# A change to a kernel

A Trainium2 kernel in raw Bass for eight cores. Each change is traced through the code before it is run; then its result is given, and at the end why.

## The inputs

From the reference program:

~~~python
kernel_name = 'mk_prb_d2_jaxref_1024_1f14f0'
~~~

The reference program's inputs, by name, type and shape, before any split over the cores:

~~~text
L0_attn_x: float32 [16, 2048, 1024]
L0_attn_Wq: float32 [1024, 1024]
L0_attn_Wk: float32 [1024, 1024]
L0_attn_Wv: float32 [1024, 1024]
L0_attn_Wg: float32 [1024, 1024]
L0_attn_bg: float32 [1024]
L0_attn_Wo: float32 [1024, 1024]
L0_ffn_W1: float32 [4096, 1024]
L0_ffn_b1: float32 [4096]
L0_ffn_W2: float32 [1024, 4096]
L0_ffn_b2: float32 [1024]
L1_attn_Wq: float32 [1024, 1024]
L1_attn_Wk: float32 [1024, 1024]
L1_attn_Wv: float32 [1024, 1024]
L1_attn_Wo: float32 [1024, 1024]
L1_attn_xsa_scale: float32 [1]
L1_ffn_W1: float32 [4096, 1024]
L1_ffn_b1: float32 [4096]
L1_ffn_W2: float32 [1024, 4096]
L1_ffn_b2: float32 [1024]
~~~

## The kernel

This version passes the check below. Parts that the changes do not touch are left out, as marked.

~~~python
import os
from contextlib import ExitStack
import numpy as np
import ml_dtypes
import concourse.bass as bass
import concourse.mybir as mybir
from concourse.bass_utils import run_bass_kernel_spmd
F32 = mybir.dt.float32
BF16 = mybir.dt.bfloat16
F8 = mybir.dt.float8e4
AF = mybir.ActivationFunctionType
ALU = mybir.AluOpType
# ... lines 13 to 15 left out
D = 1024
FF = 4096
P = 128
# ... lines 19 to 38 left out
def _consts():
    bf = ml_dtypes.bfloat16
    blk = np.zeros((P, P), dtype=np.float32)
# ... lines 42 to 54 left out
    def wait_ge(self, sem, val):
        if val <= 0 or self.met.get(sem.name, 0) >= val:
            return
        self.met[sem.name] = val
        self.e.wait_ge(sem, val)
class Turns:
    def __init__(self):
        self.at = {}
        self.used = 0
    def fill(self, key):
        self.at[key] = len(self.at)
# ... lines 66 to 86 left out
    B, S, Dm = x.shape
# ... lines 88 to 106 left out
def emit_all(nc, stack):
    K = Ctx()
    S = Sems()
    K.S = S
    K.stack = stack
    K.nc = nc
    K.pe, K.ve, K.se = Eng(nc.tensor), Eng(nc.vector), Eng(nc.scalar)
    K.sp, K.gp = Eng(nc.sync), Eng(nc.gpsimd)
    K.T0, K.T1 = Turns(), Turns()
    K.x_in = nc.dram_tensor("x_in", [2, 2048, D], F32, kind="ExternalInput")
    K.x_out = nc.dram_tensor("x_out", [2, 2048, D], F32, kind="ExternalOutput")
    K.W = {k: nc.dram_tensor(k, dev_shape(k, s), F32, kind="ExternalInput")
# ... lines 119 to 123 left out
    K.s_xn0 = nc.dram_tensor("s_xn0", [NT, P, D], BF16)
    K.s_of = nc.dram_tensor("s_of", [NT, P, D], BF16)
    K.s_xn1 = nc.dram_tensor("s_xn1", [NT, P, D], BF16)
    K.s_q1 = nc.dram_tensor("s_q1", [NT, P, D], BF16)
    K.s_x1 = nc.dram_tensor("s_x1", [NT, P, D], F32)
    K.s_x2 = nc.dram_tensor("s_x2", [NT, P, D], F32)
    K.s_w1t = [nc.dram_tensor(f"s_w1t{i}", [32, P, D], F8) for i in (0, 1)]
    K.s_w2t = [nc.dram_tensor(f"s_w2t{i}", [32, P, D], F8) for i in (0, 1)]
    K.s_wT = {k: nc.dram_tensor("s_" + k + "T", [8, P, D], BF16) for k in ATTN1}
    K.ps = stack.enter_context(nc.psum_tensor("ps", [P, 4096], F32))
    def sb(name, shape, dt):
        return stack.enter_context(nc.sbuf_tensor(name, shape, dt))
    def sem(name):
        return stack.enter_context(nc.semaphore(name))
    K.ident = sb("ident", [P, P], BF16)
    K.mask = sb("mask", [P, P], BF16)
    K.blk = sb("blk", [P, P], BF16)
    K.ones = sb("ones", [P, P], F32)
    K.onesb = sb("onesb", [P, 64], BF16)
    K.epsc = sb("epsc", [P, 1], F32)
    K.nbg = sb("nbg", [P, 8], F32)
    K.b1c0 = sb("b1c0", [P, 32], F32)
    K.sums = sb("sums", [P, 64], F32)
    K.psum2 = sb("psum2", [P, 2], F32)
    K.ws = [sb(f"ws{i}", [P, 2], F32) for i in (0, 1)]
    K.th = sb("th", [P, 2], F32)
    K.thn = sb("thn", [P, 2], F32)
    K.s1all = sb("s1all", [P, NT], F32)
    S.c_ld = sem("c_ld")
    S.ph = sem("ph")
    S.t0, S.t0e = sem("t0_full"), sem("t0_free")
    S.t1, S.t1e = sem("t1_full"), sem("t1_free")
    S.wl = [sem(f"wn_ld{i}") for i in range(6)]
    S.stg = [sem(f"stage_st{i}") for i in range(4)]
    S.p_abs = sem("prep_abs")
    S.p_sum = sem("prep_sum")
    S.p_tern = sem("prep_tern")
    K.phase = 0
    K.wl_val = {}
    K.wl_cnt = [0] * 5
    K.stg_base = [0] * 4
# ... lines 165 to 175 left out
    K.n_c = 7 * 16
    S.c_rdy = sem("c_rdy")
# ... lines 178 to 193 left out
    S = K.S
# ... lines 195 to 201 left out
def bank(K, b, n=1):
    return K.ps[:, b * 512:(b + n) * 512]
def t16(K, b, dt):
    return K.ps[:, b * 512:(b + 1) * 512].bitcast(dt)
# ... lines 206 to 208 left out
        mm = K.nc.tensor.matmul(bank(K, b0 + i), K.ones[0:1, :], row[:, i * 512:(i + 1) * 512],
                                start=True, stop=True)
# ... lines 211 to 213 left out
def by_tile(ap, t):
    return ap.rearrange("p (t j c) -> p t j c", t=t, j=8)
def prep_buffers(K, sk, tag, nw):
    nc = K.nc
    K.nw = nw
    K.wn = [sk.enter_context(nc.sbuf_tensor(f"wn{tag}{i}", [P, D], F32)) for i in range(nw)]
    K.below = [sk.enter_context(nc.sbuf_tensor(f"below{tag}{i}", [P, D], BF16)) for i in (0, 1)]
    K.tern = [sk.enter_context(nc.sbuf_tensor(f"tern{tag}{i}", [P, D], F8)) for i in range(4)]
def prep_load_wn(K, L, n):
    gp, S = K.gp, K.S
# ... lines 224 to 231 left out
    K.wl_val[(L, n)] = (s, K.wl_cnt[s] + 16)
# ... lines 233 to 245 left out
    ve, S, v = K.ve, K.S, K.nc.vector
# ... lines 247 to 259 left out
    ve, S, v = K.ve, K.S, K.nc.vector
# ... lines 261 to 268 left out
def prep_store(K, L, m):
    gp, S = K.gp, K.S
# ... lines 271 to 274 left out
def phase1(K):
    S, nc = K.S, K.nc
    with ExitStack() as sk:
        def sb(name, shape, dt):
            return sk.enter_context(nc.sbuf_tensor(name, shape, dt))
        def sem(name):
            return K.stack.enter_context(nc.semaphore(name))
        K.wproj = [sb("w" + c, [P, 8 * D], BF16) for c in "gvkq"]
        K.xt = [sb(f"xt{i}", [P, 2 * D], F32) for i in (0, 1)]
        K.xtok = [sb(f"xtok{i}", [P, D], BF16) for i in (0, 1)]
        K.xnb = [sb(f"xnb{i}", [P, 2 * D], BF16) for i in (0, 1)]
        K.kfm = [sb(f"kfm{i}", [P, 2 * D], BF16) for i in (0, 1)]
        K.qfm = [sb(f"qfm{i}", [P, 2 * D], BF16) for i in (0, 1)]
        K.vtok = [sb(f"vtok{i}", [P, 2 * D], BF16) for i in (0, 1)]
        K.ktok = [sb(f"ktok{i}", [P, 2 * D], BF16) for i in (0, 1)]
        K.G2 = [sb(f"G2{i}", [P, 2 * D], BF16) for i in (0, 1)]
        K.F = sb("F", [P, 2 * D], BF16)
        K.vtfm = sb("vtfm", [P, 2 * D], BF16)
        K.spg = [sb(f"spg{i}", [P, 512], F32) for i in (0, 1)]
        K.cs = [sb(f"cs{i}", [P, 513], F32) for i in (0, 1)]
        K.sm = [sb(f"sm{i}", [P, 4], F32) for i in (0, 1)]
        K.Tb = [sb(f"Tb{i}", [P, 16], F32) for i in (0, 1)]
        K.ees = sb("ees", [P, 16], F32)
        K.EE = [sb(f"EE{i}", [P, 16], F32) for i in (0, 1)]
        K.At = [sb(f"At{i}", [P, D], BF16) for i in (0, 1)]
        K.Wst = sb("Wst", [P, D], BF16)
        K.WT = sb("WT", [P, D], BF16)
        K.of = [sb(f"of{i}", [P, D], BF16) for i in (0, 1)]
        K.bn = sb("bn", [P, 24], F32)
        K.mv = sb("mv", [P, 4], F32)
        K.rl = sb("rl", [P, 2], F32)
        K.rstd = sb("rstd", [P, 2], F32)
        K.nb = sb("nb", [P, 2], F32)
        prep_buffers(K, sk, "a", 3)
        S.x_ld = [sem(f"x_ld{i}") for i in (0, 1)]
        S.xn_st = [sem(f"xn_st{i}") for i in (0, 1)]
        S.of_st = [sem(f"of_st{i}") for i in (0, 1)]
        S.wp_ld = [sem(f"wp_ld{i}") for i in range(4)]
        S.p_grp, S.a_h, S.v_h = sem("proj_done"), sem("proj_act"), sem("proj_ve")
        S.a_sp, S.v_cc, S.a_f = sem("softplus"), sem("gate_cc"), sem("gate_f")
        S.v_ee, S.a_ee = sem("ee_sum"), sem("ee_exp")
        S.v_st, S.a_rs, S.v_nb, S.a_xn = (sem("ln_stats"), sem("ln_rstd"),
                                          sem("ln_nb"), sem("ln_xn"))
        S.p_s, S.v_s = sem("score_done"), sem("score_mask")
        S.p_o, S.v_o = sem("out_done"), sem("out_gate")
        S.p_p, S.v_w = sem("state_done"), sem("state_decay")
        K.pcnt = {}
# ... lines 322 to 327 left out
        K.pcnt[(NB, 0)] = n
# ... lines 329 to 333 left out
        K.stg_base = [256] * 4
# ... lines 335 to 346 left out
def p1_pe(K):
    pe, S, t = K.pe, K.S, K.nc.tensor
    for it in range(-1, NB + 1):
        for g in range(16):
            if 0 <= it < NB:
# ... lines 352 to 355 left out
                xb = by_tile(K.xnb[it % 2], 2)
# ... lines 357 to 367 left out
            if it + 1 < NB and g in (5, 7):
# ... lines 369 to 372 left out
                ps = t16(K, 6, BF16)
# ... lines 374 to 377 left out
            if 0 <= it < NB and g in (9, 10, 13, 14):
# ... lines 379 to 381 left out
                if g < 12:
                    pe.wait_ge(S.v_h, 4 * (it + 1))
                    src = K.vtfm
                else:
                    pe.wait_ge(S.a_h, 12 * it + 8)
                    src = K.kfm[it % 2]
                ps = t16(K, 7, BF16)
# ... lines 389 to 394 left out
def p1_pe_chunk(K, b, c, r):
    pe, S, t = K.pe, K.S, K.nc.tensor
    ck = 2 * b + c
    kf, qf = K.kfm[b % 2], K.qfm[b % 2]
    if r in (0, 2):
# ... lines 400 to 403 left out
        for jj in range(4):
            col = (4 * h + jj) * 256 + c * P
            for par in (0, 1):
                rows = slice(par * 64, par * 64 + 64)
# ... lines 408 to 411 left out
    if r in (2, 4):
# ... lines 413 to 420 left out
        at = K.At[oh % 2]
        for jj in range(4):
            j = 4 * h + jj
            outs = [bank(K, 4)[par * 64:par * 64 + 64, jj * P:(jj + 1) * P] for par in (0, 1)]
# ... lines 425 to 451 left out
    if r == 6 and not p1_last(b, c):
# ... lines 453 to 455 left out
        ps = t16(K, 6, BF16)
# ... lines 457 to 460 left out
    S, g = K.S, K.nc.gpsimd
# ... lines 462 to 473 left out
    se, S, a = K.se, K.S, K.nc.scalar
# ... lines 475 to 541 left out
def p1_ve(K):
    ve, S, v = K.ve, K.S, K.nc.vector
# ... lines 544 to 547 left out
    for it in range(-1, NB + 1):
        lb = it + 1
        for g in range(16):
# ... lines 551 to 576 left out
            if lb < NB and g in (5, 7):
# ... lines 578 to 581 left out
                v.tensor_copy(K.xnb[lb % 2][:, tl * D:(tl + 1) * D],
                              t16(K, 6, BF16)).then_inc(S.t0e, 1)
# ... lines 584 to 590 left out
def p1_ve_gate(K, it, g):
    ve, S, v = K.ve, K.S, K.nc.vector
# ... lines 593 to 599 left out
    v.scalar_tensor_tensor(
# ... lines 601 to 603 left out
        ALU.mult, ALU.add).then_inc(S.v_cc, 1)
# ... lines 605 to 610 left out
def p1_ve_chunk(K, b, c, r):
    ve, S, v = K.ve, K.S, K.nc.vector
    ck = 2 * b + c
    if r in (0, 2):
# ... lines 615 to 617 left out
        v.tensor_tensor(K.At[sh % 2].ap().rearrange("p (h t) -> p h t", h=8),
                        bank(K, 2, 2).rearrange("p (h t) -> p h t", h=8),
                        K.mask.ap().unsqueeze(1).broadcast_to([P, 8, P]),
                        ALU.mult).then_inc(S.v_s, 1)
    if r in (2, 4):
# ... lines 623 to 628 left out
        v.tensor_tensor(K.of[ck % 2][:, h * 512:(h + 1) * 512].rearrange("p (j t) -> p j t", j=4),
                        bank(K, 4).rearrange("p (j t) -> p j t", j=4),
                        g2[:, 4 * h:4 * h + 4, c * P:(c + 1) * P],
                        ALU.mult).then_inc(S.v_o, 1)
    if r in (4, 5) and not p1_last(b, c):
# ... lines 634 to 637 left out
        v.tensor_tensor(K.Wst[:, h * 512:(h + 1) * 512].rearrange("p (j t) -> p j t", j=4),
                        bank(K, 5).rearrange("p (j t) -> p j t", j=4),
                        ee[:, 8 * c + 4 * h:8 * c + 4 * h + 4].unsqueeze(2).broadcast_to([P, 4, P]),
                        ALU.mult).then_inc(S.v_w, 1)
    if r == 6 and not p1_last(b, c):
        k = K.T0.take(("wt", b, c))
        ve.wait_ge(S.t0, k + 1)
        v.tensor_tensor(K.WT.ap().rearrange("p (j t) -> p j t", j=8),
                        t16(K, 6, BF16).rearrange("p (j t) -> p j t", j=8),
                        K.blk.ap().unsqueeze(1).broadcast_to([P, 8, P]),
                        ALU.mult).then_inc(S.t0e, 1)
def p1_sp(K):
    sp, S, s = K.sp, K.S, K.nc.sync
    x = K.x_in.ap().rearrange("b (n t p) d -> (b n) p t d", t=2, p=P)
    for it in range(-1, NB + 1):
# ... lines 653 to 662 left out
        if it + 1 < NB:
            n = it + 1
            sp.wait_ge(S.t0e, K.T0.at[("x", n, 1)] + 1)
# ... lines 666 to 675 left out
def phase2(K):
    S, nc = K.S, K.nc
    with ExitStack() as sk:
        def sb(name, shape, dt):
            return sk.enter_context(nc.sbuf_tensor(name, shape, dt))
        def sem(name):
            return K.stack.enter_context(nc.semaphore(name))
# ... lines 683 to 726 left out
def p2_pe(K):
    pe, S, t = K.pe, K.S, K.nc.tensor
    for n in range(NF + 1):
        for ft in range(32):
            h = 32 * n + ft
            if n < NF:
# ... lines 733 to 735 left out
                xb = by_tile(K.xnB[n % 2], 4)
# ... lines 737 to 741 left out
            if n >= 1 and ft >= 8 and ft % 6 in (2, 3) and ft < 28:
                tl = 4 * (n - 1) + (ft - 8) // 6
                if ft % 6 == 2:
# ... lines 745 to 747 left out
                    ps = t16(K, 6, BF16)
# ... lines 749 to 752 left out
                else:
# ... lines 754 to 756 left out
                    ps = t16(K, 7, BF16)
# ... lines 758 to 765 left out
        for tt in range(4):
            u = 4 * n + tt
            b0 = 2 + 2 * (u % 2)
# ... lines 769 to 785 left out
def p2_gp(K):
    S, gp, g = K.S, K.gp, K.nc.gpsimd
    g.dma_start(K.wo.ap().rearrange("p (j e) -> p j e", j=8),
                K.W["L0_attn_Wo"].ap().rearrange("(j p) e -> p j e", p=P)).then_inc(S.wo_ld, 16)
    for i in range(64):
        prep_load_wn(K, 1, i)
        if i % 2 == 0:
            k = i // 2
            g.dma_start(K.s_wT[ATTN1[k // 8]].ap()[k % 8],
                        K.W[ATTN1[k // 8]].ap()[k % 8]).then_inc(S.wT_cv, 16)
# ... lines 796 to 801 left out
    for i in range(4):
        gp.wait_ge(S.stg[i], K.stg_base[i] + 16 * 16)
    gp.wait_ge(S.wT_cv, 16 * 32)
def p2_se(K):
    se, S, a = K.se, K.S, K.nc.scalar
    for n in range(NF + 1):
        for ft in range(32):
# ... lines 809 to 818 left out
            if n >= 1 and ft >= 5 and ft < 29:
                if ft % 6 == 5 and ft < 24:
                    tl = 4 * (n - 1) + ft // 6
                    se.wait_ge(S.v_xc, tl + 1)
                    if tl >= 1:
                        se.wait_ge(S.t1, K.T1.at[("x1", tl - 1)] + 1)
                    a.activation(K.xn1[:], K.xc[:], AF.Identity,
                                 scale=K.rs2[:, tl % 4:tl % 4 + 1]).then_inc(S.a_x1, 1)
                if ft % 6 == 4 and ft >= 10:
# ... lines 828 to 831 left out
                    a.activation(K.xst[tl % 2][:], t16(K, 7, BF16), AF.Copy).then_inc(S.t1e, 1)
# ... lines 833 to 835 left out
def p2_ve(K):
    ve, S, v = K.ve, K.S, K.nc.vector
    mv = K.mv2.ap().rearrange("p (t s) -> p t s", t=4)
    for n in range(NF + 1):
        for ft in range(32):
            if n >= 1 and ft == 3:
                ve.wait_ge(S.a_sd, n)
                v.reciprocal(K.rs2[:], K.std[:])
                v.drain()
            if n >= 1 and ft % 6 == 4 and ft < 24:
# ... lines 846 to 855 left out
                v.tensor_scalar(K.qm[:, 1:2], K.qm[:, 0:1], rs, 1e-5, ALU.mult, ALU.max)
                v.drain()
                v.reciprocal(K.qm[:, 2:3], K.qm[:, 1:2])
                v.tensor_scalar_mul(K.s1all[:, tl:tl + 1], K.qm[:, 1:2], 1.0 / 127.0)
                v.drain()
                v.tensor_scalar(K.qm[:, 3:4], K.qm[:, 2:3], rs, 127.0, ALU.mult, ALU.mult)
                v.drain()
                if tl >= 1:
                    ve.wait_ge(S.t0, K.T0.at[("q", tl - 1)] + 1)
                ve.wait_ge(S.x1_st[i], 16 * n)
                v.tensor_scalar(K.xr[i][:], K.xc[:], K.qm[:, 3:4], RND, ALU.mult, ALU.add)
# ... lines 867 to 869 left out
            if n >= 1 and ft >= 9 and ft % 6 == 3 and ft < 28:
# ... lines 871 to 874 left out
                v.tensor_copy(K.qst[tl % 2][:], t16(K, 6, BF16)).then_inc(S.t0e, 1)
            if n < NF and ft >= 28:
                tt = ft - 28
                ve.wait_ge(S.xr_ld[tt], 16 * (n + 1))
                v.tensor_tensor(K.xr[tt][:], K.xr[tt][:], K.b2bc[:], ALU.add)
# ... lines 880 to 883 left out
        for tt in range(4):
            u = 4 * n + tt
            ve.wait_ge(S.p_f2, u + 1)
            v.drain()
            v.tensor_tensor(K.xr[tt][:], K.xr[tt][:], bank(K, 2 + 2 * (u % 2), 2),
                            ALU.add).then_inc(S.v_acc, 1)
            v.drain()
            for q in (0, 1):
                v.bn_stats(K.bn2[:, tt * 12 + q * 6:tt * 12 + (q + 1) * 6],
                           K.xr[tt][:, q * 512:(q + 1) * 512])
            v.drain()
            v.bn_aggr(mv[:, tt, :], K.bn2[:, tt * 12:(tt + 1) * 12])
            if n >= 4 and tt < 3:
                for i in range(4 if tt == 2 else 6):
                    prep_tern(K, 1, 16 * (n - 4) + 6 * tt + i)
        v.drain().then_inc(S.v_mv, 1)
def p2_sp(K):
    sp, S, s = K.sp, K.S, K.nc.sync
    x = K.x_in.ap().rearrange("b (t p) d -> (b t) p d", p=P)
    def load_w(dst, src, q, done):
        s.dma_start(dst[:, q * 4 * D:(q + 1) * 4 * D].rearrange("p (t c) -> p t c", t=4),
                    src.ap()[4 * q:4 * q + 4].rearrange("t p c -> p t c")).then_inc(done[q], 16)
# ... lines 906 to 909 left out
    s.dma_start(K.b2row[:], K.W["L0_ffn_b2"].ap().rearrange("(o f) -> o f", o=1)).then_inc(S.b2_ld, 16)
# ... lines 911 to 913 left out
    for n in range(NF + 1):
        for ft in range(32):
# ... lines 916 to 924 left out
            if n < NF and ft in (6, 12, 18, 24):
                tt = ft // 6 - 1
                sp.wait_ge(S.v_q, 4 * (n - 1) + tt + 1)
                sp.wait_ge(S.x1_st[tt], 16 * n)
                s.dma_start(K.xr[tt][:], x[4 * n + tt]).then_inc(S.xr_ld[tt], 16)
            if n >= 1 and ft >= 10 and ft < 30 and ft % 6 in (4, 5):
                tl = 4 * (n - 1) + (ft - 10) // 6
                if ft % 6 == 4:
                    sp.wait_ge(S.t0e, K.T0.at[("q", tl)] + 1)
                    s.dma_start(K.s_q1.ap()[tl], K.qst[tl % 2][:]).then_inc(S.q_st[tl % 2], 16)
                else:
                    sp.wait_ge(S.t1e, K.T1.at[("x1", tl)] + 1)
                    s.dma_start(K.s_xn1.ap()[tl], K.xst[tl % 2][:]).then_inc(S.xs_st[tl % 2], 16)
        if n == NF:
            break
        for tt in range(4):
            u = 4 * n + tt
            sp.wait_ge(S.v_acc, u + 1)
            s.dma_start(K.s_x1.ap()[u], K.xr[tt][:]).then_inc(S.x1_st[tt], 16)
    for i in range(4):
        sp.wait_ge(S.x1_st[i], 16 * NF)
# ... lines 946 to 1001 stand in the diff
        def sb(name, shape, dt):
# ... lines 1003 to 1025 stand in the diff
        K.xh = [sb(f"xh{i}_", [P, 512], F32) for i in range(NXH)]
        K.nxs = sb("nxs", [P, 1], F32)
        K.xsr = sb("xsr", [1, 1], F32)
        K.xeps = sb("xeps", [P, 1], F32)
        S.wk_ld = [sem(f"wk_ld{i}") for i in (0, 1)]
# ... lines 1031 to 1037 stand in the diff
        S.v_od, S.v_pr, S.v_at = sem("o_copied"), sem("o_prod"), sem("attn_done")
        S.xh_ld = [sem(f"xh_ld{i}") for i in range(NXH)]
        S.x2_st = [sem(f"x2_st{i}") for i in range(NXH)]
        p3_plan(K)
        p3_pe(K)
# ... lines 1043 to 1051 stand in the diff
    t.matmul(bank(K, 5)[:, 0:1], K.ones[0:1, :], K.xsr[:], start=True,
             stop=True).then_inc(S.p_nx, 1)
    pe.wait_ge(S.v_nx, 1)
# ... lines 1055 to 1102 stand in the diff
    f = K.F[g]
    bk = 6 + f % 2
# ... lines 1105 to 1147 stand in the diff
    p3_se_norm(K, 0)
    for i in range(NS):
        se.wait_ge(S.p_qk, i + 1)
        if i >= NP:
            se.wait_ge(S.p_av, i - NP + 1)
        a.activation(K.Pr[i % NP][:], bank(K, 2 * (i % 2), 2), AF.Exp,
                     bias=-14.0, scale=0.125).then_inc(S.a_ex, 1)
        if i % 256 == 64 * 3 + 46 and i < 768:
            p3_se_norm(K, i // 256 + 1)
def p3_se_norm(K, half):
    se, S, a = K.se, K.S, K.nc.scalar
    se.wait_ge(S.v_ssq, 16 * (half + 1))
    a.activation(K.lsq[:], K.ssq[:], AF.Ln, bias=K.xeps[:])
    a.drain()
    se.wait_ge(S.v_ut, 8 * half)
    a.activation(K.rsv[:], K.lsq[:], AF.Exp, scale=-0.5).then_inc(S.a_rsv, 1)
# ... lines 1164 to 1169 stand in the diff
    for g in K.pro:
        p3_ve_take(K, g)
# ... lines 1172 to 1187 stand in the diff
    half, pp = divmod(u, 4)
# ... lines 1189 to 1198 stand in the diff
    u, qc = divmod(m, 4)
    ve.wait_ge(S.p_av, 16 * (m + 1))
# ... lines 1201 to 1208 stand in the diff
    f = K.F[g]
    ps = bank(K, 6 + f % 2)
    ve.wait_ge(S.p_f, f + 1)
    if kind in "KQ":
        ve.wait_ge(S.p_qk, 64 * (u - 1))
        dst = (K.kT if kind == "K" else K.qT)[u % 2]
        v.tensor_copy(dst[:, n * 512:(n + 1) * 512], ps).then_inc(S.v_fe, 1)
# ... lines 1216 to 1236 stand in the diff
                      t16(K, 6 + f % 2, BF16)).then_inc(S.v_fe, 1)
    elif kind == "W":
        k = 32 * u + n
        ve.wait_ge(S.xh_ld[k % NXH], 16 * (k // NXH + 1))
# ... lines 1241 to 1259 stand in the diff
    def load_wv(half):
        s.dma_start(K.wvT.ap().rearrange("p (i c) -> p i c", i=4),
                    K.s_wT["L1_attn_Wv"].ap()[4 * (half % 2):4 * (half % 2) + 4]
                    .rearrange("i p c -> p i c")).then_inc(S.wv_ld, 16)
    s.dma_start(K.xsr[:], K.W["L1_attn_xsa_scale"].ap().rearrange("(o f) -> o f", o=1)
                ).then_inc(S.nx_ld, 16)
    load_x(0)
    load_wv(0)
    for n in (1, 2, 3):
        load_x(n)
    load_kq(0)
    load_kq(1)
# ... lines 1272 to 1290 stand in the diff
        if kind == "W":
            p3_sp_half(K, 32 * u + n, True)
            if 32 * u + n + NXH < 64:
# ... lines 1294 to 1299 stand in the diff
    cols = slice(hf * 512, (hf + 1) * 512)
    if out:
        sp.wait_ge(S.v_fe, K.F[("W", k // 32, k % 32)] + 1)
        s.dma_start(K.s_x2.ap()[tl][:, cols], K.xh[k % NXH][:]).then_inc(S.x2_st[k % NXH], 16)
    else:
        sp.wait_ge(S.x2_st[k % NXH], 16 * (k // NXH))
        s.dma_start(K.xh[k % NXH][:], K.s_x1.ap()[tl][:, cols]).then_inc(S.xh_ld[k % NXH], 16)
def phase4(K):
    S, nc = K.S, K.nc
    with ExitStack() as sk:
        def sb(name, shape, dt):
            return sk.enter_context(nc.sbuf_tensor(name, shape, dt))
        def sem(name):
            return K.stack.enter_context(nc.semaphore(name))
        K.u1 = sb("u1", [P, 32 * D], F8)
        K.u2 = sb("u2", [P, 32 * D], F8)
        K.q1 = [sb(f"q1{i}", [P, D], BF16) for i in range(3)]
        K.x2 = [sb(f"x2{i}", [P, D], F32) for i in range(3)]
        K.h4 = [sb(f"h4{i}", [P, FF], BF16) for i in (0, 1)]
        K.q2 = sb("q2", [P, FF], BF16)
# ... lines 1320 to 1346 left out
def p4_pe(K):
    pe, S, t = K.pe, K.S, K.nc.tensor
    w1 = K.u1.ap().rearrange("p (i j r) -> p i j r", i=32, j=8)
    for it in range(NT + 1):
        for fc in range(8):
            n = 8 * it + fc
            if it < NT:
# ... lines 1354 to 1356 left out
                for j in range(8):
                    mm = t.matmul(bank(K, n % 2).rearrange("p (a b) -> p a b", a=4),
# ... lines 1359 to 1361 left out
            if it >= 1 and fc % 2 == 1:
# ... lines 1363 to 1365 left out
                if q % 2 == 0:
                    k = K.T0.fill(("h", it - 1, q))
                    pe.wait_ge(S.t0e, k)
                    ps = t16(K, 6, BF16)
                else:
                    k = K.T1.fill(("h", it - 1, q))
                    pe.wait_ge(S.t1e, k)
                    ps = t16(K, 7, BF16)
                for j in range(8):
                    mm = t.transpose(ps[:, j * P:(j + 1) * P],
                                     hh[:, (8 * q + j) * P:(8 * q + j + 1) * P], K.ident[:])
                mm.then_inc(S.t0 if q % 2 == 0 else S.t1, 1)
        if it >= 1:
            u = it - 1
            pe.wait_ge(S.v_o4, u - 1)
            b0 = 2 + 2 * (u % 2)
            for ft in range(32):
                q = ft // 8
                pe.wait_ge(S.t1e if q % 2 else S.t0e,
                           (K.T1 if q % 2 else K.T0).at[("h", u, q)] + 1)
                pe.wait_ge(S.w2_ld[ft // 4], 32)
                for hf in (0, 1):
                    mm = t.matmul(bank(K, b0 + hf), K.q2[:, ft * P:(ft + 1) * P],
                                  K.u2[:, ft * D + hf * 512:ft * D + (hf + 1) * 512],
                                  start=ft == 0, stop=ft == 31)
            mm.then_inc(S.p_o4, 1)
def p4_se(K):
    se, S, a = K.se, K.S, K.nc.scalar
    for it in range(NT + 1):
        for fc in range(8):
            n = 8 * it + fc
            if it < NT:
                se.wait_ge(S.v_z, n + 1)
                if it >= 2:
                    se.wait_ge(S.t0, K.T0.at[("h", it - 2, 2)] + 1)
                    se.wait_ge(S.t1, K.T1.at[("h", it - 2, 3)] + 1)
                a.activation(K.h4[it % 2][:, fc * 512:(fc + 1) * 512], K.z[n % 2][:],
                             AF.Gelu).then_inc(S.a_g4, 1)
            if it >= 1 and fc in (3, 7):
# ... lines 1405 to 1407 left out
                a.activation(K.q2[:, q * D:(q + 1) * D], t16(K, 7, BF16),
                             AF.Copy).then_inc(S.t1e, 1)
def p4_ve(K):
# ... lines 1411 to 1413 left out
    for it in range(NT + 1):
# ... lines 1415 to 1417 left out
        for fc in range(8):
            n = 8 * it + fc
            if it < NT:
                ve.wait_ge(S.p_g4, n + 1)
                ve.wait_ge(S.a_g4, n - 1)
                v.scalar_tensor_tensor(K.z[n % 2][:], bank(K, n % 2), K.s1w[:, it:it + 1],
                                       K.b1bc[:, fc * 512:(fc + 1) * 512],
                                       ALU.mult, ALU.add).then_inc(S.v_z, 1)
                if fc >= 1:
                    p4_ve_max(K, it, fc - 1)
            if it >= 1 and fc in (1, 5):
# ... lines 1429 to 1431 left out
                v.tensor_copy(K.q2[:, q * D:(q + 1) * D], t16(K, 6, BF16)).then_inc(S.t0e, 1)
        if it < NT:
# ... lines 1434 to 1444 left out
            for q in range(4):
                cols = slice(q * D, (q + 1) * D)
# ... lines 1447 to 1450 left out
        if it >= 1:
            u = it - 1
            ve.wait_ge(S.p_o4, u + 1)
            b0 = 2 + 2 * (u % 2)
            v.scalar_tensor_tensor(K.x2[u % 3][:], bank(K, b0, 2), K.s2[u % 2][:],
                                   K.x2[u % 3][:], ALU.mult, ALU.add).then_inc(S.v_o4, 1)
# ... lines 1457 to 1460 left out
def p4_sp(K):
    sp, S, s = K.sp, K.S, K.nc.sync
    xo = K.x_out.ap().rearrange("b (t p) d -> (b t) p d", p=P)
    def load_u(dst, src, q, done):
        s.dma_start(dst[:, q * 4 * D:(q + 1) * 4 * D].rearrange("p (t c) -> p t c", t=4),
                    src.ap()[4 * q:4 * q + 4].rearrange("t p c -> p t c")).then_inc(done[q], 16)
# ... lines 1467 to 1490 left out
~~~

## The check

Each version is built for the chip and then run in the instruction-level simulator with its race detector on. The run must end, and the outputs must be finite and agree with the reference within bounds. A version can fail by a data race, a semaphore race, a deadlock, NaN or inf, wrong values, a read of memory that it has not written, or a refusal by the build. The simulator fills memory that was never written with NaN and refuses most reads of bytes that still belong to an earlier tile.

## Change 1, to the kernel above

~~~diff
--- before.py
+++ after.py
@@ -946,56 +946,43 @@
     for i in (0, 1):
         sp.wait_ge(S.q_st[i], 16 * NT // 2)
         sp.wait_ge(S.xs_st[i], 16 * NT // 2)
-LAG = 2
-NP = 6
+NP = 7
 NU = 16
 NS = NU * 64
 NXH = 4
+NAT = 9
 def p3_plan(K):
-    K.wins = []
-    for m in range(64):
-        K.wins.append([])
+    K.slots = [[] for m in range(256)]
+    K.pro = [("V", 0, t) for t in range(16)] + [(c, 0, k) for k in range(4) for c in "KQ"]
+    K.tail = [("W", 1, t) for t in range(16, 24)] + [("D", 63, 0)]
+    K.tail += [("W", 1, t) for t in range(24, 32)]
     for u in range(NU):
-        b, p = divmod(u, 8)
-        g = [("U", u, 0), ("U", u, 1)]
-        if p in (2, 3, 6, 7) and u < 14:
-            half = (u + 2) // 4
-            g += [("V", half, 8 * (p % 2) + t) for t in range(8)]
+        p = u % 4
+        turns = [("U", u, 0), ("U", u, 1)]
+        values, outs, kq = [], [], []
+        if p >= 2 and u < 14:
+            values = [("V", (u + 2) // 4, 8 * (p - 2) + t) for t in range(8)]
         if u < 15:
-            g += [(c, u + 1, k) for k in range(4) for c in "KQ"]
+            kq = [(c, u + 1, k) for k in range(4) for c in "KQ"]
         if u in (8, 9):
-            g += [("W", 0, 16 * (u - 8) + t) for t in range(16)]
-        sizes = {2: (2, 0, 0, 0), 10: (3, 3, 3, 1), 18: (5, 5, 6, 2), 26: (7, 7, 7, 5)}[len(g)]
-        for c in range(4):
-            K.wins[4 * u + c], g = g[:sizes[c]], g[sizes[c]:]
-    K.wins[62] = [("W", 1, t) for t in range(8)]
-    K.wins[63] = [("W", 1, t) for t in range(8, 16)]
-    K.pro = [("V", 0, t) for t in range(16)] + [(c, 0, k) for k in range(4) for c in "KQ"]
-    K.F = {}
-    for g in K.pro:
-        K.F[g] = len(K.F)
-    for m in range(64):
-        if m >= 1:
-            K.F[("D", m - 1, 0)] = len(K.F)
-        for g in K.wins[m]:
-            K.F[g] = len(K.F)
-    K.F[("D", 63, 0)] = len(K.F)
-    K.tail = [("W", 1, t) for t in range(16, 32)]
-    for g in K.tail:
-        K.F[g] = len(K.F)
-def p3_pieces(K, i):
-    if i < 5:
-        return []
-    m, r = divmod(i - 5, 16)
-    if m > 63:
-        return []
-    if r == 0:
-        return [(("D", m - 1, 0), 0)] if m >= 1 else []
-    g = K.wins[m]
-    n = 8 * len(g)
-    span = 8 if m % 4 == 3 and len(g) <= 2 else 15
-    lo, hi = n * min(r - 1, span) // span, n * min(r, span) // span
-    return [(g[k // 8], k % 8) for k in range(lo, hi)]
+            outs = [("W", 0, 16 * (u - 8) + t) for t in range(16)]
+        if p == 3 or u == 9:
+            order = turns + values + outs + kq
+        else:
+            order = turns + kq + values + outs
+        pieces = [(g, j) for g in order for j in range(8)]
+        n = len(pieces)
+        for k in range(16):
+            K.slots[16 * u + k] += pieces[n * k // 16:n * (k + 1) // 16]
+    for k in range(8):
+        K.slots[248 + k] += [(("W", 1, 2 * k + t), j) for t in (0, 1) for j in range(8)]
+    for m in range(63):
+        K.slots[4 * m + 6].insert(0, (("D", m, 0), 7))
+    done = [g for g in K.pro]
+    for slot in K.slots:
+        done += [g for g, j in slot if j == 7]
+    done += K.tail
+    K.F = {g: f for f, g in enumerate(done)}
 def phase3(K):
     S, nc = K.S, K.nc
     with ExitStack() as sk:
@@ -1003,23 +990,22 @@
             return sk.enter_context(nc.sbuf_tensor(name, shape, dt))
         def sem(name):
             return K.stack.enter_context(nc.semaphore(name))
-        K.xk = [sb(f"xk{i}_", [P, 4 * D], BF16) for i in range(6)]
+        K.xk = [sb(f"xk{i}_", [P, 4 * D], BF16) for i in range(5)]
         K.wk = [sb(f"wk{i}_", [P, D], BF16) for i in (0, 1)]
         K.wq = [sb(f"wq{i}_", [P, D], BF16) for i in (0, 1)]
         K.wvT = sb("wvT", [P, 4 * D], BF16)
         K.woT = sb("woT", [P, 8 * D], BF16)
         K.kT = [sb(f"kT{i}_", [P, 2048], BF16) for i in (0, 1)]
         K.qT = [sb(f"qT{i}_", [P, 2048], BF16) for i in (0, 1)]
-        K.vk = sb("vk", [P, 6 * 2048], BF16)
+        K.vk = sb("vk", [P, 6 * 16 * 192], BF16)
         K.uT = [sb(f"uT{i}_", [P, 2048], BF16) for i in (0, 1)]
-        K.at = sb("at", [P, 10 * 2048], BF16)
+        K.at = sb("at", [P, NAT * 2048], BF16)
         K.Pr = [sb(f"Pr{i}_", [P, D], BF16) for i in range(NP)]
         K.utok = sb("utok", [P, 2048], BF16)
         K.OD = sb("OD", [P, D], F32)
         K.prod = sb("prod", [P, 512], BF16)
         K.tq = sb("tq", [P, 512], F32)
         K.Rc = sb("Rc", [P, 512], F32)
-        K.vsq = sb("vsq", [P, 512], F32)
         K.ssq = sb("ssq", [P, 128], F32)
         K.lsq = sb("lsq", [P, 128], F32)
         K.rsv = sb("rsv", [P, 128], F32)
@@ -1031,7 +1017,8 @@
         S.wq_ld = [sem(f"wq_ld{i}") for i in (0, 1)]
         S.wv_ld, S.wo1_ld = sem("wv_ld"), sem("wo1_ld")
         S.nx_ld, S.p_nx, S.v_nx = sem("nx_ld"), sem("nx_spread"), sem("nx_ready")
-        S.xk_ld = [sem(f"xk_ld{i}") for i in range(6)]
+        S.xk_ld = [sem(f"xk_ld{i}") for i in range(5)]
+        S.d_sh, S.p_tl = sem("d_moved"), sem("tiles_swapped")
         S.p_f, S.v_fe = sem("fill_done"), sem("fill_taken")
         S.v_ssq, S.a_rsv, S.v_ut = sem("v_ssq"), sem("v_rsqrt"), sem("u_tok")
         S.p_qk, S.a_ex, S.p_av = sem("qk_done"), sem("exp_done"), sem("av_done")
@@ -1043,9 +1030,9 @@
         p3_se(K)
         p3_ve(K)
         p3_sp(K)
-def p3_vk(K, u, kt, par):
-    c = (u % 6) * 2048 + kt * P + par * 64
-    return K.vk[:, c:c + 64]
+        p3_gp(K)
+def p3_vk4(K):
+    return K.vk.ap().rearrange("p (s t g e) -> p s t g e", s=6, t=16, g=3)
 def p3_pe(K):
     pe, S, t = K.pe, K.S, K.nc.tensor
     pe.wait_ge(S.nx_ld, 16)
@@ -1055,48 +1042,74 @@
     for g in K.pro:
         for j in range(8):
             p3_pe_piece(K, g, j)
-    for i in range(NS + 6):
-        if i < NS:
-            u, qc, kt = i // 64, i // 16 % 4, i % 16
-            if i % 64 == 0:
-                pe.wait_ge(S.v_fe, K.F[("Q", u, 3)] + 1)
-            if i >= 2:
-                pe.wait_ge(S.a_ex, i - 1)
-            b0 = 2 * (i % 2)
-            for par in (0, 1):
-                rows = slice(par * 64, par * 64 + 64)
-                mm = t.matmul(bank(K, b0 + par), K.kT[u % 2][rows, kt * P:(kt + 1) * P],
-                              K.qT[u % 2][rows, qc * 512:(qc + 1) * 512], start=True, stop=True)
-            mm.then_inc(S.p_qk, 1)
-        if LAG <= i < NS + LAG:
-            p3_pe_av(K, i - LAG)
-        for g, j in p3_pieces(K, i):
-            p3_pe_piece(K, g, j)
-    p3_pe_piece(K, ("D", 63, 0), 0)
-    for g in K.tail:
+    for i in range(NS):
+        u, qc, kt = i // 64, i // 16 % 4, i % 16
+        if i % 64 == 0:
+            pe.wait_ge(S.v_fe, K.F[("Q", u, 3)] + 1)
+        if i >= 2:
+            pe.wait_ge(S.a_ex, i - 1)
+        b0 = 2 * (i % 2)
+        for par in (0, 1):
+            rows = slice(par * 64, par * 64 + 64)
+            mm = t.matmul(bank(K, b0 + par), K.kT[u % 2][rows, kt * P:(kt + 1) * P],
+                          K.qT[u % 2][rows, qc * 512:(qc + 1) * 512], start=True, stop=True)
+        mm.then_inc(S.p_qk, 1)
+        c, r = divmod(i, 4)
+        if r == 0:
+            for g, j in K.slots[c]:
+                p3_pe_piece(K, g, j)
+        elif c >= 1:
+            p3_pe_av(K, 4 * c - 4, r)
+    p3_pe_av(K, NS - 4, 1)
+    for g in K.tail[0:1]:
         for j in range(8):
             p3_pe_piece(K, g, j)
-def p3_pe_av(K, i):
-    pe, S, t = K.pe, K.S, K.nc.tensor
-    u, kt = i // 64, i % 16
-    if kt == 0:
-        pe.wait_ge(S.v_od, i // 16)
-        pe.wait_ge(S.v_fe, K.F[("V", u // 4, 15)] + 1)
-    pe.wait_ge(S.a_ex, i + 1)
-    pr = K.Pr[i % NP]
-    for par in (0, 1):
-        t.matmul(bank(K, 4)[par * 64:par * 64 + 64, :], p3_vk(K, u, kt, par),
-                 pr[:, par * 512:(par + 1) * 512],
-                 start=kt == 0, stop=kt == 15, skip_group_check=True)
-    for par in (0, 1):
-        mm = t.matmul(bank(K, 5)[par * 64:par * 64 + 64, :], K.onesb[:],
-                      pr[:, par * 512:(par + 1) * 512],
-                      start=kt == 0, stop=kt == 15, skip_group_check=True)
-    mm.then_inc(S.p_av, 1)
+    p3_pe_av(K, NS - 4, 2)
+    for g in K.tail[1:2]:
+        for j in range(8):
+            p3_pe_piece(K, g, j)
+    p3_pe_av(K, NS - 4, 3)
+    for g in K.tail[2:]:
+        for j in range(8) if g[0] != "D" else (7,):
+            p3_pe_piece(K, g, j)
+def p3_pe_av(K, a, r):
+    pe, S = K.pe, K.S
+    if r == 1:
+        if a % 16 == 0:
+            pe.wait_ge(S.v_od, a // 16)
+            pe.wait_ge(S.v_fe, K.F[("V", a // 256, 15)] + 1)
+        pe.wait_ge(S.a_ex, a + 2)
+        p3_pe_near(K, a)
+        p3_pe_near(K, a + 1).then_inc(S.p_tl, 1)
+    elif r == 2:
+        pe.wait_ge(S.a_ex, a + 4)
+        pe.wait_ge(S.p_tl, a // 2 + 1)
+        p3_pe_cross(K, a).then_inc(S.p_av, 1)
+        p3_pe_cross(K, a + 1).then_inc(S.p_av, 1)
+        p3_pe_cross(K, a + 2)
+        p3_pe_cross(K, a + 3).then_inc(S.p_tl, 1)
+    else:
+        pe.wait_ge(S.p_tl, a // 2 + 2)
+        p3_pe_near(K, a + 2).then_inc(S.p_av, 1)
+        p3_pe_near(K, a + 3).then_inc(S.p_av, 1)
+def p3_pe_near(K, i):
+    t, pr = K.nc.tensor, K.Pr[i % NP]
+    c = (i // 64 % 6 * 16 + i % 16) * 192
+    t.matmul(bank(K, 4), K.vk[0:64, c:c + 128], pr[0:64, 0:512],
+             start=i % 16 == 0, stop=False, skip_group_check=True)
+    return t.matmul(bank(K, 5), K.vk[64:P, c + 64:c + 192], pr[64:P, 512:D],
+                    start=i % 16 == 0, stop=i % 16 == 15, skip_group_check=True)
+def p3_pe_cross(K, i):
+    t, pr = K.nc.tensor, K.Pr[i % NP]
+    c = (i // 64 % 6 * 16 + i % 16) * 192
+    t.matmul(bank(K, 5), K.vk[0:64, c + 64:c + 192], pr[0:64, 512:D],
+             start=False, stop=False, skip_group_check=True)
+    return t.matmul(bank(K, 4), K.vk[64:P, c:c + 128], pr[64:P, 0:512],
+                    start=False, stop=False, skip_group_check=True)
 def p3_xk(K, b, tile):
     n = 4 * b + tile // 4
-    K.pe.wait_ge(K.S.xk_ld[n % 6], 16 * (n // 6 + 1))
-    return by_tile(K.xk[n % 6], 4)
+    K.pe.wait_ge(K.S.xk_ld[n % 5], 16 * (n // 5 + 1))
+    return by_tile(K.xk[n % 5], 4)
 def p3_pe_piece(K, g, j):
     pe, S, t = K.pe, K.S, K.nc.tensor
     kind, u, n = g
@@ -1105,43 +1118,36 @@
     if j == 0:
         pe.wait_ge(S.v_fe, f - 1)
     o = bank(K, bk)
-    last = j == 7
-    for par in (0, 1):
-        hs = slice(par * 64, par * 64 + 64)
-        if kind in "KQ":
-            xb = p3_xk(K, u // 8, 4 * n)
-            pe.wait_ge((S.wk_ld if kind == "K" else S.wq_ld)[u % 2], 16 * (u // 2 + 1))
-            w = (K.wk if kind == "K" else K.wq)[u % 2]
-            mm = t.matmul(o[hs].rearrange("p (a b) -> p a b", a=4),
-                          w[:, j * P + par * 64:j * P + par * 64 + 64], xb[:, :, j, :],
-                          start=j == 0, stop=j == 7, skip_group_check=True)
-        elif kind == "V":
-            xb = p3_xk(K, u // 2, n)
-            pe.wait_ge(S.wv_ld, 16 * (u + 1))
-            wv = K.wvT.ap().rearrange("p (i j r) -> p i j r", i=4, j=8)
-            mm = t.matmul(o[hs].rearrange("p (a b) -> p a b", a=4),
-                          xb[:, n % 4, j, hs], wv[:, :, j, :],
-                          start=j == 0, stop=j == 7, skip_group_check=True)
-        elif kind == "U":
-            pe.wait_ge(S.v_ut, 2 * u + n + 1)
-            c = (8 * n + j) * P
-            mm = t.transpose(t16(K, bk, BF16)[hs, j * P:(j + 1) * P],
-                             K.utok[:, c + par * 64:c + par * 64 + 64], K.ident[:])
-        elif kind == "W":
-            tt, hf = n // 2, n % 2
-            pe.wait_ge(S.wo1_ld, 16)
-            pe.wait_ge(S.v_at, 32 if u == 0 else 61 + n // 8)
-            w = K.woT.ap().rearrange("p (i j r) -> p i j r", i=8, j=8)
-            c = ((8 * u + j) % 10) * 2048 + tt * P + par * 64
-            mm = t.matmul(o[hs].rearrange("p (a b) -> p a b", a=4),
-                          K.at[:, c:c + 64], w[:, 4 * hf:4 * hf + 4, j, :],
-                          start=j == 0, stop=j == 7, skip_group_check=True)
-        else:
-            pe.wait_ge(S.v_pr, u + 1)
-            last = True
-            mm = t.matmul(o[hs], K.blk[:, hs], K.prod[:], start=True, stop=True,
-                          skip_group_check=True)
-    if last:
+    if kind in "KQ":
+        xb = p3_xk(K, u // 8, 4 * n)
+        pe.wait_ge((S.wk_ld if kind == "K" else S.wq_ld)[u % 2], 16 * (u // 2 + 1))
+        w = (K.wk if kind == "K" else K.wq)[u % 2]
+        mm = t.matmul(o.rearrange("p (a b) -> p a b", a=4), w[:, j * P:(j + 1) * P],
+                      xb[:, :, j, :], start=j == 0, stop=j == 7, skip_group_check=True)
+    elif kind == "V":
+        xb = p3_xk(K, u // 2, n)
+        pe.wait_ge(S.wv_ld, 16 * (u + 1))
+        wv = K.wvT.ap().rearrange("p (i j r) -> p i j r", i=4, j=8)
+        mm = t.matmul(o.rearrange("p (a b) -> p a b", a=4), xb[:, n % 4, j, :],
+                      wv[:, :, j, :], start=j == 0, stop=j == 7, skip_group_check=True)
+    elif kind == "U":
+        pe.wait_ge(S.v_ut, 2 * u + n + 1)
+        c = (8 * n + j) * P
+        mm = t.transpose(t16(K, bk, BF16)[:, j * P:(j + 1) * P], K.utok[:, c:c + P], K.ident[:])
+    elif kind == "W":
+        tt, hf = n // 2, n % 2
+        pe.wait_ge(S.wo1_ld, 16)
+        pe.wait_ge(S.v_at, 32 if u == 0 else 61 + n // 8)
+        w = K.woT.ap().rearrange("p (i j r) -> p i j r", i=8, j=8)
+        c = ((8 * u + j) % NAT) * 2048 + tt * P
+        mm = t.matmul(o.rearrange("p (a b) -> p a b", a=4), K.at[:, c:c + P],
+                      w[:, 4 * hf:4 * hf + 4, j, :], start=j == 0, stop=j == 7,
+                      skip_group_check=True)
+    else:
+        pe.wait_ge(S.v_pr, u + 1)
+        pe.wait_ge(S.v_fe, f - 1)
+        mm = t.matmul(o, K.blk[:], K.prod[:], start=True, stop=True, skip_group_check=True)
+    if j == 7:
         mm.then_inc(S.p_f, 1)
 def p3_se(K):
     se, S, a = K.se, K.S, K.nc.scalar
@@ -1164,6 +1170,7 @@
 def p3_ve(K):
     ve, S, v = K.ve, K.S, K.nc.vector
     v.memset(K.xeps[:], XSA_EPS)
+    v.memset(K.vk.ap().rearrange("p (k g e) -> p k g e", g=3, e=64)[:, :, 1, :], 1.0)
     ve.wait_ge(S.p_nx, 1)
     v.tensor_scalar_mul(K.nxs[:], bank(K, 5)[:, 0:1], -1.0)
     v.drain().then_inc(S.v_nx, 1)
@@ -1172,16 +1179,24 @@
         if g == ("V", 0, 15):
             for hf in (0, 1):
                 p3_ve_utok(K, 0, hf)
-    for i in range(NS + 6):
-        if i % 16 == 1 and 17 <= i < NS + 2:
-            p3_ve_end(K, (i - 17) // 16)
-        for g, j in p3_pieces(K, i):
-            if j == 7 or g[0] == "D":
-                p3_ve_take(K, g)
+    for i in range(NS):
+        if i % 4 == 0:
+            for g, j in K.slots[i // 4]:
+                if j == 7:
+                    p3_ve_take(K, g)
+        if i % 16 == 3 and i >= 19:
+            p3_ve_end(K, i // 16 - 1)
+        if i % 16 == 5 and i >= 19:
+            p3_ve_recip(K, i // 16 - 1)
         if i % 64 in (58, 61) and i // 64 < 15:
             p3_ve_utok(K, i // 64 + 1, (i % 64 - 58) // 3)
-    p3_ve_take(K, ("D", 63, 0))
-    for g in K.tail:
+    for g in K.tail[0:2]:
+        p3_ve_take(K, g)
+    p3_ve_end(K, 63)
+    for g in K.tail[2:6]:
+        p3_ve_take(K, g)
+    p3_ve_recip(K, 63)
+    for g in K.tail[6:]:
         p3_ve_take(K, g)
 def p3_ve_utok(K, u, hf):
     ve, S, v = K.ve, K.S, K.nc.vector
@@ -1189,10 +1204,9 @@
     ve.wait_ge(S.a_rsv, half + 1)
     if u >= 1:
         ve.wait_ge(S.p_f, K.F[("U", u - 1, hf)] + 1)
-    c = (u % 6) * 2048 + hf * D
     r = K.rsv.ap().rearrange("p (t h) -> p t h", t=16)[:, 8 * hf:8 * hf + 8, 2 * pp:2 * pp + 2]
     v.tensor_tensor(K.utok[:, hf * D:(hf + 1) * D].rearrange("p (t h e) -> p t h e", t=8, h=2),
-                    K.vk[:, c:c + D].rearrange("p (t h e) -> p t h e", t=8, h=2),
+                    p3_vk4(K)[:, u % 6, 8 * hf:8 * hf + 8, 0:3:2, :],
                     r.unsqueeze(3).broadcast_to([P, 8, 2, 64]), ALU.mult).then_inc(S.v_ut, 1)
 def p3_ve_end(K, m):
     ve, S, v = K.ve, K.S, K.nc.vector
@@ -1201,8 +1215,13 @@
     v.drain()
     v.tensor_copy(K.OD[:], bank(K, 4, 2)).then_inc(S.v_od, 1)
     v.drain()
-    v.tensor_tensor(K.prod[:], K.OD[:, 0:512], K.uT[u % 2][:, qc * 512:(qc + 1) * 512],
+    cols = slice(qc * 512, (qc + 1) * 512)
+    v.tensor_tensor(K.prod[0:64, :], K.OD[0:64, 0:512], K.uT[u % 2][0:64, cols], ALU.mult)
+    v.tensor_tensor(K.prod[64:P, :], K.OD[64:P, 512:D], K.uT[u % 2][64:P, cols],
                     ALU.mult).then_inc(S.v_pr, 1)
+def p3_ve_recip(K, m):
+    K.ve.wait_ge(K.S.d_sh, 32 * (m + 1))
+    K.nc.vector.reciprocal(K.Rc[:], K.Rc[:])
 def p3_ve_take(K, g):
     ve, S, v = K.ve, K.S, K.nc.vector
     kind, u, n = g
@@ -1216,21 +1235,21 @@
     elif kind == "V":
         ve.wait_ge(S.p_av, 64 * (4 * u - 2))
         s0 = 4 * u % 6
-        vk = K.vk.ap().rearrange("p (s k) -> p s k", s=6)[:, :, n * P:(n + 1) * P]
-        src = ps.rearrange("p (s k) -> p s k", s=4)
+        vk = p3_vk4(K)[:, :, n, 0:3:2, :]
+        src = ps.rearrange("p (s h e) -> p s h e", s=4, h=2)
         k = min(4, 6 - s0)
         if k < 4:
             v.tensor_copy(vk[:, 0:4 - k], src[:, k:4])
         v.tensor_copy(vk[:, s0:s0 + k], src[:, 0:k])
         v.drain().then_inc(S.v_fe, 1)
-        sq = K.vsq.ap().rearrange("p (s k) -> p s k", s=4)
+        sq = K.tq.ap().rearrange("p (s h e) -> p s h e", s=4, h=2)
         if k < 4:
             v.tensor_tensor(sq[:, k:4], vk[:, 0:4 - k], vk[:, 0:4 - k], ALU.mult)
         v.tensor_tensor(sq[:, 0:k], vk[:, s0:s0 + k], vk[:, s0:s0 + k], ALU.mult)
         v.drain()
         if u >= 1:
             ve.wait_ge(S.a_rsv, u)
-        v.tensor_reduce(K.ssq[:, 8 * n:8 * n + 8], K.vsq.ap().rearrange("p (h e) -> p h e", h=8),
+        v.tensor_reduce(K.ssq[:, 8 * n:8 * n + 8], K.tq.ap().rearrange("p (h e) -> p h e", h=8),
                         axis=AX.X, op=ALU.add).then_inc(S.v_ssq, 1)
     elif kind == "U":
         v.tensor_copy(K.uT[u % 2][:, n * D:(n + 1) * D],
@@ -1241,19 +1260,20 @@
         v.tensor_tensor(K.xh[k % NXH][:], K.xh[k % NXH][:], ps, ALU.add).then_inc(S.v_fe, 1)
     else:
         ut = K.uT[u // 4 % 2][:, (u % 4) * 512:(u % 4 + 1) * 512]
+        v.drain()
         v.scalar_tensor_tensor(K.tq[:], ps, K.nxs[:], ut, ALU.mult, ALU.mult).then_inc(S.v_fe, 1)
-        v.reciprocal(K.Rc[:], K.OD[:, 512:D])
         v.drain()
-        v.tensor_tensor(K.tq[:], K.tq[:], K.OD[:, 0:512], ALU.add)
+        v.tensor_tensor(K.tq[0:64, :], K.tq[0:64, :], K.OD[0:64, 0:512], ALU.add)
+        v.tensor_tensor(K.tq[64:P, :], K.tq[64:P, :], K.OD[64:P, 512:D], ALU.add)
         v.drain()
-        c = (u // 4 % 10) * 2048 + (u % 4) * 512
+        c = (u // 4 % NAT) * 2048 + (u % 4) * 512
         v.tensor_tensor(K.at[:, c:c + 512], K.tq[:], K.Rc[:], ALU.mult).then_inc(S.v_at, 1)
 def p3_sp(K):
     sp, S, s = K.sp, K.S, K.nc.sync
     def load_x(n):
-        s.dma_start(K.xk[n % 6].ap().rearrange("p (t c) -> p t c", t=4),
+        s.dma_start(K.xk[n % 5].ap().rearrange("p (t c) -> p t c", t=4),
                     K.s_xn1.ap()[4 * n:4 * n + 4].rearrange("t p c -> p t c")
-                    ).then_inc(S.xk_ld[n % 6], 16)
+                    ).then_inc(S.xk_ld[n % 5], 16)
     def load_kq(u):
         s.dma_start(K.wk[u % 2][:], K.s_wT["L1_attn_Wk"].ap()[u % 8]).then_inc(S.wk_ld[u % 2], 16)
         s.dma_start(K.wq[u % 2][:], K.s_wT["L1_attn_Wq"].ap()[u % 8]).then_inc(S.wq_ld[u % 2], 16)
@@ -1272,19 +1292,18 @@
     s.dma_start(K.woT.ap().rearrange("p (i c) -> p i c", i=8),
                 K.s_wT["L1_attn_Wo"].ap().rearrange("i p c -> p i c")).then_inc(S.wo1_ld, 16)
     load_x(4)
-    load_x(5)
     for k in range(NXH):
         p3_sp_half(K, k, False)
     sp.wait_ge(S.p_f, K.F[("V", 0, 15)] + 1)
     load_wv(1)
-    for g in K.pro[-1:] + [g for w in K.wins for g in w] + K.tail:
+    for g in K.pro[-1:] + [g for c in K.slots for g, j in c if j == 7] + K.tail:
         kind, u, n = g
         if kind == "Q" and n == 3 and u + 2 < NU:
             sp.wait_ge(S.p_f, K.F[g] + 1)
             load_kq(u + 2)
-        if kind == "Q" and u == 7 and n < 2:
+        if kind == "Q" and u == 7 and n < 3:
             sp.wait_ge(S.p_f, K.F[g] + 1)
-            load_x(6 + n)
+            load_x(5 + n)
         if kind == "V" and n == 15 and u < 3:
             sp.wait_ge(S.p_f, K.F[g] + 1)
             load_wv(u + 1)
@@ -1294,6 +1313,13 @@
                 p3_sp_half(K, 32 * u + n + NXH, False)
     for i in range(NXH):
         sp.wait_ge(S.x2_st[i], 16 * (64 // NXH))
+def p3_gp(K):
+    gp, S, g = K.gp, K.S, K.nc.gpsimd
+    for m in range(64):
+        gp.wait_ge(S.v_od, m + 1)
+        gp.wait_ge(S.v_at, m)
+        g.dma_start(K.Rc[0:64, :], K.OD[64:P, 0:512]).then_inc(S.d_sh, 16)
+        g.dma_start(K.Rc[64:P, :], K.OD[0:64, 512:D]).then_inc(S.d_sh, 16)
 def p3_sp_half(K, k, out):
     sp, S, s = K.sp, K.S, K.nc.sync
     tl, hf = k // 2, k % 2
~~~

### Trace

1. The diff in order:
- `NP` goes to 7; `NAT = 9` is new; `LAG` goes.
- `p3_plan` builds 256 `K.slots`, fills `K.tail`, and numbers `K.F` by where `j == 7` stands.
- Buffers: `xk` has 5, `vk` is 192 wide with a ones block, `at` has 9 slots, `vsq` is gone.
- Semaphores `d_sh` and `p_tl` are new.
- `p3_pe` and `p3_pe_av` go in groups of four, with near and cross matmuls in banks 4 and 5.
- `p3_pe_piece` uses whole 128-wide operands and banks 6 and 7; D waits on `v_fe`.
- `p3_ve` has a new order, `p3_ve_recip`, a split `prod`, and `tq` in place of `vsq`.
- `p3_sp` loads five x blocks; `p3_gp` moves denominators from `OD` to `Rc`.

2. Space per partition: `xk` −8192, `vk` 36864−24576 = +12288, `at` −4096, `Pr` +2048, `vsq` −2048. The sum is 0 bytes, so the printed buffers do not grow.

3. Do different row tiles write one PSUM bank together? Near writes rows 0:64 into bank 4 and rows 64:P into bank 5; cross swaps them. The Trainium skill's PSUM page warns that different row tiles may not access one bank at the same time. For a=0, near(1) increments `p_tl` to 1, and cross waits `a // 2 + 1` = 1. Cross(3) makes it 2, and r==3 waits 2. For a=4 the waits are 3 and 4, for a=1020 they are 511 and 512. The TensorE page states that matmuls finish in program order, so the last one stands for its predecessors. Closed. `start` is set only in near at i%16==0, first in each bank.

4. Are numerator and denominator placed right? Bank 4 has lhsT columns [head 0, ones], so rows 0:64 hold O and 64:P the sums; bank 5 is [ones, head 1]. `K.Rc[0:64, :]` comes from `K.OD[64:P, 0:512]` and the other half from `K.OD[0:64, 512:D]`. The ones are written by `v.memset(...[:, :, 1, :], 1.0)` before the drain that raises `v_nx`, which PE awaits; the V take writes `0:3:2` only. Correct.

5. `Rc` and `OD` hand-off: gpsimd waits `v_od` m+1 and `v_at` m, so D(m−1) has read `Rc`. `recip` waits 32*(m+1), the whole of both DMAs, before VE can reach end(m+1) and rewrite `OD`. D begins with a drain after `recip`. Ordered.

6. `Pr` with NP=7: exp(4c+2) needs `p_av` 4c−4, which the preceding group's r==3 gives; exp(4c+3) needs 4c−3, given by r==3 at 4c+3. PE's QK(4c+4) waits on `a_ex` 4c+3. No cycle there.

7. `at` with 9 slots: unit 9 reuses slot 0. D(36) stands in slot 150 and writes tokens 0–511, while W(0,16..31) of unit 9 reads tokens from 1024 and ends in slot 155; D(38), the first to write 1024 on, is in slot 158. Closed. `xk`: loads 5, 6, 7 replace blocks 0, 1, 2 after Q(7,n), and V halves 0 and 1 are finished by unit 3.

8. The V wait `64 * (4 * u - 2)` for u=1 is 128. Unit 2 has 18 groups, 144 pieces, 9 a slot; V starts at piece 80, slot 40, i=160. `p_av` reaches 128 at i=131. Met.

9. Can a group open across a slot border clash with an inserted D? D has index fD and the open group fD+1, so the banks differ. The open group's j==0 wait is `f - 1` = fD, meaning all entries before D have been taken, and VE takes those without needing D. D itself waits `v_fe` fD−1. Sound while only D completes inside an open group.

10. Does anything else complete inside an open group? For u=15: `p` = 3, `values` empty (u<14 false), `kq` empty (u<15 false), `outs` empty. So n = 16 and `n * k // 16` gives one piece a slot: U(15,0) j=0..7 in slots 240–247, U(15,1) j=0..7 in slots 248–255. Next, `K.slots[248 + k] +=` appends two whole W groups to each of those same slots. Slot 248 is thus U(15,1) j=0, then W(1,0), W(1,1); slot 255 is U(15,1) j=7, then W(1,14), W(1,15).

11. The index that follows: `done += [g for g, j in slot if j == 7]` places U(15,1) after W(1,0..13) in slots 248–254, and after D(61) (slot 250) and D(62) (slot 254). Call f0 the index of W(1,0); then f(U(15,1)) = f0+14+2 = f0+16.

12. PE at i=992, c=248, first piece U(15,1) j=0 runs `if j == 0: pe.wait_ge(S.v_fe, f - 1)`, that is `v_fe` ≥ f0+15. `v_fe` rises once per take in F order; entries before f0 give at most f0. The other 15 takes are W(1,0..13) and D(61), with D(62) the sixteenth. Each take waits `ve.wait_ge(S.p_f, f + 1)`, and `p_f` for W(1,0) is raised only by PE matmuls issued later in this same slot. Could another engine raise `v_fe`? Every printed increment is in `p3_ve_take`. PE therefore waits on itself through VE, at every timing. ScalarE stops for want of QK, and VE stops at W(1,0).

13. A second effect of the same spreading: U(15,0) is taken at slot 247, i=988, but `p3_ve_end(60)` at i=979 reads `uT[1]` columns 0:512, still unit 13's. That would give wrong values for that quarter, without a race since VE drains between the two, in the take of D(60). The run cannot end to show it.

14. Units 0–14 escape both: the smallest has 10 groups, 5 pieces a slot, so U(14,1) ends in slot 227, i=908, ahead of end(56) at i=915, with no groups appended inside.

15. Forecast: the row-tile swap, denominators and buffer reuse hold. The certain fault is U(15,1) opened in slot 248 with an index sixteen entries ahead of what VE can have taken; PE should hang there, before any output comparison.

Verdict before the run: it deadlocks (chance of passing: 3 in 100).

### Result

The version deadlocked.

~~~text
DeadlockException: Deadlock detected!
simulate(): machine quiescent with 5 timeline(s) still parked — deadlock:
  Core 0: DVE waits for PE, PE waits for DVE.
  Core 0: DVE is stuck at I-35143 (EventSemaphore, just before kernel.py:1216): av_done (Sem216) is 956 and must be >= 960. PE I-29438 (Matmult, kernel.py:1107) would add 1, but comes 15 instructions after I-29423, where PE is stuck; 67 more instructions would add to it.
  Core 0: PE is stuck at I-29423 (EventSemaphore, just before kernel.py:1136): fill_taken (Sem210) is 313 and must be >= 314. DVE I-35153 (TensorScalarPtr, kernel.py:1264) would add 1, but comes 10 instructions after I-35143, where DVE is stuck; 38 more instructions would add to it.
  Core 0: SP is stuck at I-35521 (EventSemaphore, just before kernel.py:1329): fill_taken (Sem210) is 313 and must be >= 317. DVE I-35153 (TensorScalarPtr, kernel.py:1264) would add 1, but comes 10 instructions after I-35143, where DVE is stuck; 38 more instructions would add to it.
  Core 0: ACT is stuck at I-33127 (EventSemaphore, just before kernel.py:1159): qk_done (Sem214) is 961 and must be >= 962. PE I-29428 (Matmult, kernel.py:1054) would add 1, but comes 5 instructions after I-29423, where PE is stuck; 62 more instructions would add to it.
  Core 0: PL is stuck at I-35880 (EventSemaphore, just before kernel.py:1321): o_copied (Sem217) is 59 and must be >= 60. DVE I-35145 (TensorCopy, kernel.py:1216) would add 1, but comes 2 instructions after I-35143, where DVE is stuck; 4 more instructions would add to it.
~~~

## Trying a fix

PE has `fill_taken` 313 and needs 314; DVE has `av_done` 956 and needs 960, in `p3_ve_end(59)`. `qk_done` 961 puts PE in slot 240, at `U(15,0)` j=0. Through D(58) there are 24+30+48+120+32+59 = 313 entries. Unit 15's 16 pieces go one a slot, so `U(15,0)` ends in slot 247, behind D(59) and D(60), with index 315. Its opening wait, `f - 1` = 314, needs D(59), which PE issues only in slot 242. Step 9 missed that one group may enclose two D entries; the fault of steps 10 to 12 lies behind it. The new even spreading over 16 slots set this off. Unit 15 must enclose at most one D per group and end before slot 248; changing its spacing cures this and step 13 without weakening a bank wait.

~~~diff
--- before.py
+++ after.py
@@ -973,6 +973,7 @@
         pieces = [(g, j) for g in order for j in range(8)]
         n = len(pieces)
-        for k in range(16):
-            K.slots[16 * u + k] += pieces[n * k // 16:n * (k + 1) // 16]
+        span = 8 if u == 15 else 16
+        for k in range(span):
+            K.slots[16 * u + k] += pieces[n * k // span:n * (k + 1) // span]
     for k in range(8):
         K.slots[248 + k] += [(("W", 1, 2 * k + t), j) for t in (0, 1) for j in range(8)]
~~~

`U(15,0)` fills slots 240 to 243 around D(59) alone, and `U(15,1)` slots 244 to 247 around D(60) alone. Their indices are 314 and 316, so neither opening wait needs its enclosed D. `uT` is ready at i=972, before `p3_ve_end(60)` at 979, and the appended W groups meet no open group. No buffer or semaphore total changes. The remaining risk is the tail, phase 4 or a value fault that the hang hid. Chance of passing: 87 in 100.

The patched version passed the check.

The pass confirms the cure: with `span = 8`, D(59) alone finishes inside U(15,0) and D(60) alone inside U(15,1), and both are closed before slot 248. That also removes the faults of steps 10 to 13. The patched version was not run on a chip. It adds no wait; it gives up only the even spread of unit 15, whose slots 248 to 255 now carry the W groups and D entries.

## Why change 1 failed

`K.F` numbers groups by finish, yet `pe.wait_ge(S.v_fe, f - 1)` runs at a group's opening, so at most one other entry may finish inside it. Before the change, D came at `r == 0` and each group ran whole within one window. In units 0 to 14 at least five pieces a slot keep a group within three slots, while D's stand four apart. A chip would hang too: the skill's page on hangs names unsatisfiable semaphore waits as a cause (not run).

The trace in hindsight. The forecast of a hang and the spreading in step 10 are right; the blocked group is wrong. Step 9, "Sound while only D completes inside an open group", is false, since two D's may do so. Steps 12 and 15 put the stop at "i=992" and "slot 248"; U(15,1)'s wait, 331, is never reached. Step 12's "VE stops at W(1,0)" is false too: DVE stops in `p3_ve_end(K, 59)`.

Step 12's "D(62) the sixteenth" is false: `insert(0` puts it fourteenth, W(1,13) sixteenth. Step 6's "given by r==3 at 4c+3" is false: cross at r==2, i = 4c+2, already raises `p_av` to 4c−3.

Step 13's stale `uT` (not run) is absent from the patched version: U(15,0) is taken at slot 243, i = 972, before 979. The pass settles the closed doubts for the simulator.

To carry over. When groups are numbered by where they finish but wait on that number when they open, count every entry that finishes between a group's first and last piece, above all in the unit with the fewest pieces; here two were already fatal.
